# A change to a kernel

A Trainium2 kernel in raw Bass. Each change is traced through the code before it is run; then its result is given, and at the end why.

## The inputs

The reference program's inputs, by name, type and shape:

~~~text
x: float32 [8, 128, 256]
ctx_512: float32 [8, 128, 64]
L0_attn_in_proj_w: float32 [1024, 256]
L0_attn_conv_w: float32 [512, 4]
L0_attn_x_proj_w: float32 [160, 512]
L0_attn_dt_proj_w: float32 [512, 128]
L0_attn_dt_proj_b: float32 [512]
L0_attn_A_log: float32 [512, 16]
L0_attn_D: float32 [512]
L0_attn_out_proj_w: float32 [256, 512]
L0_xattn_Wq: float32 [2048, 256]
L0_xattn_w_kc_q: float32 [16, 128, 192]
L0_xattn_w_kc_kv: float32 [16, 128, 64]
L0_xattn_W_qr: float32 [16, 192, 64]
L0_xattn_W_kr: float32 [16, 64, 64]
L0_xattn_Wo: float32 [256, 2048]
L0_ffn_w_up: float32 [512, 256]
L0_ffn_w_down: float32 [256, 512]
~~~

## The kernel

This version passes the check below. Parts that the changes do not touch are left out, as marked.

~~~python
from contextlib import ExitStack
import numpy as np
import concourse.bass as bass
from concourse import mybir
F32 = mybir.dt.float32
BF16 = mybir.dt.bfloat16
ALU = mybir.AluOpType
ACT = mybir.ActivationFunctionType
AX = mybir.AxisListType
P = 128
T = 8
DM = 256
DI = 512
NST = 16
CONV = 4
RANK = 128
NH = 16
DQ = 192
HQ = DQ // 2
DC = 64
FF = 512
TOK = T * P
KM = DM // P
CI = DI // P
SA = 2
AG = NST // SA
NA = 4
RING = 4
DRING = 8
G = 4
HG = NH // G
QC = HG * HQ // P
LN_EPS = 1e-5
Q_EPS = 1e-5
QB = 127.0
ROUND = 1.5 * 2.0 ** 23
# ... lines 37 to 39 left out
def need(eng, sem, count):
    if isinstance(count, int) and count <= 0:
        return
    eng.wait_ge(sem, count)
def decoder_layer(nc, x_fm, x_rows, wx, wz, conv_w, w_xp, w_dt, b_dt, a_log, d_skip, w_out,
                  w_q, w_kcq, w_qr, w_kr, w_kckv, w_o, ctx_kv, w_up, w_dn,
                  ident_c, rope_q, rope_kv, had, out, zs_dram, ud_dram, x1_dram):
    with ExitStack() as stack:
        def sb(name, shape, dt=F32):
            return stack.enter_context(nc.sbuf_tensor(name, shape, dt))
        def sem(name):
            return stack.enter_context(nc.semaphore(name))
        ps = stack.enter_context(nc.psum_tensor("ps", [P, 8, 512], F32))
        Mw = sb("Mw", [P, KM, 2, NH * HQ])
        Nw = sb("Nw", [P, G, 2, 4, P])
        Pw = sb("Pw", [P, NH // 2, DM])
        ident = sb("ident", [P, P])
        identb = sb("identb", [P, P], BF16)
        ones = sb("ones", [P, P])
        wupq = sb("wupq", [P, KM, FF], BF16)
        wdnq = sb("wdnq", [P, FF // P, DM], BF16)
        kv_eo = sb("kv_eo", [P, T, 2, P])
        kv_rows = sb("kv_rows", [P, T, DC])
        x1T = sb("x1T", [P, KM, TOK])
        w_out_s = sb("w_out_s", [P, CI, DM])
        reg_a = sb("reg_a", [P, 9216])
        reg_b = sb("reg_b", [P, 12288])
        reg_c = sb("reg_c", [P, 8192])
        diag = sb("diag", [P, DRING, P])
        yT = sb("yT", [P, CI, P])
        x_t = sb("x_t", [P, DM])
        zs_t = sb("zs_t", [P, DI])
        ud_t = sb("ud_t", [P, DI])
        x1 = sb("x1", [P, DM])
        bc = sb("bc", [P, T, 2 * NST])
        convw_s = sb("convw_s", [P, CI, CONV])
        bdt_s = sb("bdt_s", [P, CI])
        dsk_s = sb("dsk_s", [P, CI])
        rkv_s = sb("rkv_s", [P, 2, DC])
        small = sb("small", [P, 64])
        fsum, wsc, rws = small[:, 0:2], small[:, 2:4], small[:, 4:6]
        neghalf = small[:, 6:7]
        stats, aggr = small[:, 8:14], small[:, 14:16]
        veps, rstd = small[:, 16:17], small[:, 17:18]
        negm = small[:, 20:28].rearrange("p (b h) -> p b h", b=2)
        sums = small[:, 28:36].rearrange("p (b h) -> p b h", b=2)
        rsum = small[:, 36:40]
# ... lines 87 to 97 left out
        U = reg_b[:, 0:4096].rearrange("p (c n) -> p c n", c=CI)
        E = reg_b[:, 4096:8192].rearrange("p (c n) -> p c n", c=CI)
        RX = reg_b[:, 8192:12288].rearrange("p (c n) -> p c n", c=CI)
        xT = reg_c[:, 0:2048].rearrange("p (k n) -> p k n", k=KM)
        wx_s = reg_c[:, 2048:3072].rearrange("p (k n) -> p k n", k=KM)
        wz_s = reg_c[:, 3072:4096].rearrange("p (k n) -> p k n", k=KM)
        dtr = reg_c[:, 4096:5120]
        wxp_s = reg_c[:, 5120:5760].rearrange("p (c n) -> p c n", c=CI)
        zs_st = reg_c[:, 6144:8192].rearrange("p (b n) -> p b n", b=2)
        wdt_s = zs_t[:, :]
        bcT = x_t[:, :]
        diag_d = ud_t[:, :].rearrange("p (c n) -> p c n", c=CI)
        squares = [x1T[:, 0, :], x1T[:, 1, :]] + [
            Pw[:, 4 * i:4 * i + 4, :].rearrange("p a m -> p (a m)") for i in range(2)]
        ud_st = Nw[:, :, :, :, :].rearrange("p g a c n -> p (g a c n)").rearrange(
            "p (c t n) -> p c t n", c=CI, t=T)
        kv_flat = kv_eo[:, :, :, :].rearrange("p t e n -> p (t e n)")
        wup_raw, wdn_raw = kv_flat[:, 0:1024], kv_flat[:, 1024:2048]
        kvdup = diag[:, :, :]
        ctx_s = yT[:, :, :].rearrange("p c n -> p (c n)").rearrange("p (t d) -> p t d", t=T)
        Abc = reg_a[:, 0:NST * DI].rearrange("p (n d) -> p n d", n=NST)
        H = reg_b[:, 0:NST * DI].rearrange("p (n d) -> p n d", n=NST)
        dA = reg_b[:, 8192:12288].rearrange("p (b n d) -> p b n d", b=RING, n=SA)
        delta_r = reg_c[:, 0:4096].rearrange("p (t d) -> p t d", t=T)
        du_r = reg_c[:, 4096:8192].rearrange("p (t d) -> p t d", t=T)
        ropeq_s = reg_a[:, 0:1536].rearrange("p (w a c n) -> p w a c n", w=2, a=2, c=QC)
        had_s = reg_a[:, 1536:1536 + P]
        x2_new = reg_a[:, 1792:1792 + DM]
        off = [0]
        def carve(n):
            off[0] += n
            return reg_b[:, off[0] - n:off[0]]
        pc = carve(1536).rearrange("p (b a c n) -> p b a c n", b=2, a=2, c=QC)
        psn = carve(1536).rearrange("p (b a c n) -> p b a c n", b=2, a=2, c=QC)
        rq = carve(1536).rearrange("p (b a c n) -> p b a c n", b=2, a=2, c=QC)
        qk = carve(512).rearrange("p (b i n) -> p b i n", b=2, i=2)
        prob = carve(1024).rearrange("p (b h n) -> p b h n", b=2, h=HG)
        probT = carve(1024).rearrange("p (b h n) -> p b h n", b=2, h=HG)
        kv_step = carve(64)
        ctxT = carve(1024).rearrange("p (i n) -> p i n", i=NH // 2)
        x1r = carve(256)
        xpre2 = carve(256)
        x2 = carve(256)
        x2T = carve(256).rearrange("p (k n) -> p k n", k=KM)
        qf = carve(512)
        hr = carve(512)
        hT = carve(512).rearrange("p (k n) -> p k n", k=FF // P)
        x3 = carve(256)
        xh = carve(256)
        qb16 = carve(256).bitcast(BF16)
        qT16 = carve(256).bitcast(BF16).rearrange("p (k n) -> p k n", k=FF // P)
        names = ("xT xT2 wx wz small1 xp a1 a2 a3 ffw ctx consts wout abc0 abc1 abc2 abc3").split()
        ld = {n: sem("ld_" + n) for n in names}
        pe_job = sem("pe_job")
        act_free = sem("act_free")
        dve_free = sem("dve_free")
        tap3 = sem("tap3"); conv_s = sem("conv_s"); silu_s = sem("silu_s")
        abs_s = sem("abs_s"); exp_s = sem("exp_s")
        soft_s = sem("soft_s"); sqr_s = sem("sqr_s")
        delta_s = sem("delta_s"); du_s = sem("du_s"); diagd_s = sem("diagd_s")
        z_out = [sem(f"z_out{i}") for i in range(2)]; ud_out = sem("ud_out")
        kvp = sem("kvp"); kv_ready = sem("kv_ready")
        nzero = sem("nzero"); wzero = sem("wzero"); kvzero = sem("kvzero"); cst = sem("cst")
        ffs = sem("ffs"); ffq = sem("ffq")
        abc_s = sem("abc_s")
        dve_passed = sem("dve_passed"); pool_passed = sem("pool_passed"); act_passed = sem("act_passed")
        arg_s = sem("arg_s"); da_s = sem("da_s"); dah_s = sem("dah_s"); h_s = sem("h_s")
        diag_s = sem("diag_s"); y_s = sem("y_s")
        st_x = sem("st_x"); st_z = sem("st_z"); st_u = sem("st_u")
        y2_s = sem("y2_s"); yTm = sem("yTm"); yTe = sem("yTe")
        op_s = sem("op_s"); ln1 = sem("ln1"); rs1 = sem("rs1"); x1_s = sem("x1_s")
        x1Tm = sem("x1Tm"); x1Te = sem("x1Te"); x1_out = sem("x1_out")
        ld_rope = sem("ld_rope"); ld_had = sem("ld_had")
        xa_s = sem("xa_s"); ropem = sem("ropem"); radd = sem("radd"); qmm = sem("qmm")
        qev = sem("qev"); smm = sem("smm"); mx = sem("mx"); pexp = sem("pexp"); ptm = sem("ptm")
        pte = sem("pte"); cxm = sem("cxm"); rcp = sem("rcp")
        nrm = sem("nrm"); kvs_s = sem("kvs_s"); cte = sem("cte")
        st_x1 = sem("st_x1"); om = sem("om"); ln2 = sem("ln2"); rs2 = sem("rs2"); x2_s = sem("x2_s")
        t5m = sem("t5m"); t5e = sem("t5e"); t6m = sem("t6m"); q1c = sem("q1c"); q1_s = sem("q1_s")
        t7m = sem("t7m"); t7e = sem("t7e"); t8m = sem("t8m"); relu_s = sem("relu_s"); sq_s = sem("sq_s")
        t9m = sem("t9m"); t9e = sem("t9e"); t10m = sem("t10m"); q2c = sem("q2c"); q2_s = sem("q2_s")
        t11m = sem("t11m"); t11e = sem("t11e"); xr_s = sem("xr_s")
        t12m = sem("t12m"); ln3 = sem("ln3"); rs3 = sem("rs3")
        x3_s = sem("x3_s"); out_s = sem("out_s"); deq_s = sem("deq_s")
        lev_s = sem("lev_s"); lev2_s = sem("lev2_s"); xh_s = sem("xh_s")
        def row(kind, *cs):
            return [(kind, c) for c in cs]
        def turns(*cs):
            return [(kind, c) for c in cs for kind in ("TDELTA", "TDU")]
        jobs = row("X", *range(CI)) + row("Z", 0, 1) + row("FF", 0) + row("DTR", 0)
        jobs += row("DT", *range(CI)) + row("BC", 0) + row("UD", *range(CI)) + row("BCT", 0) + row("M", 0, 1, 2, 3)
        jobs += row("Z", 2, 3) + row("M", 4, 5, 6, 7)
        jobs += row("KV", 0) + turns(0) + row("N", *range(QC)) + turns(1, 2, 3) + row("P", 0, 1)
        by_act = ("Z", "DTR", "N", "P", "TDELTA", "TDU", "UD")
        pos = {job: j for j, job in enumerate(jobs)}
        freed = {}
        tally = {"act": 0, "dve": 0}
        for kind, c in jobs:
            who = "act" if kind in by_act else "dve"
            tally[who] += 1
            freed[(kind, c)] = (who, tally[who])
        def pair(job):
            return ps[:, 2 * (pos[job] % 4):2 * (pos[job] % 4) + 2, :]
        def flat(job):
            return pair(job).rearrange("p a n -> p (a n)")
        def query_products(p, i):
            h = 2 * p + i
            return (Mw[:, :, :, h * HQ:(h + 1) * HQ],
                    pair(("M", p))[:, i, 0:2 * DQ].rearrange("p (k a j) -> p k a j", k=KM, a=2))
        block = stack.enter_context(nc.Block())
        @block.sync
        def _(sp):
            sp.dma_start(wx_s, wx).then_inc(ld["wx"], 16)
            sp.dma_start(xT[:, :, 0:512], x_fm[:, :, 0:512]).then_inc(ld["xT"], 16)
            sp.dma_start(xT[:, :, 512:TOK], x_fm[:, :, 512:TOK]).then_inc(ld["xT2"], 16)
            sp.dma_start(convw_s[:, :, :], conv_w).then_inc(ld["small1"], 16)
            sp.dma_start(bdt_s[:, :], b_dt).then_inc(ld["small1"], 16)
            sp.dma_start(dsk_s[:, :], d_skip).then_inc(ld["small1"], 16)
            sp.dma_start(wz_s, wz).then_inc(ld["wz"], 16)
            sp.dma_start(ident[:, :], ident_c).then_inc(ld["consts"], 16)
            sp.dma_start(wxp_s, w_xp).then_inc(ld["xp"], 16)
            sp.dma_start(wdt_s, w_dt).then_inc(ld["xp"], 16)
            sp.dma_start(ctx_s, ctx_kv).then_inc(ld["ctx"], 16)
            sp.dma_start(rkv_s[:, :, :], rope_kv).then_inc(ld["ctx"], 16)
            sp.dma_start(wup_raw, w_up).then_inc(ld["ffw"], 16)
            sp.dma_start(wdn_raw, w_dn).then_inc(ld["ffw"], 16)
            sp.dma_start(wq_s, w_q).then_inc(ld["a1"], 16)
            sp.dma_start(kcq_s, w_kcq).then_inc(ld["a1"], 16)
            sp.dma_start(w_out_s[:, :, :], w_out).then_inc(ld["wout"], 16)
            def store_gates(p):
                sp.wait_ge(act_free, freed[("Z", p)][1])
                sp.dma_start(zs_dram[2 * p:2 * p + 2].rearrange("t b d -> b t d"),
                             zs_st[:, p % 2, :].rearrange("p (t d) -> p t d", t=2)).then_inc(z_out[p % 2], 16)
# ... lines 231 to 238 left out
            sp.wait_ge(pe_job, pos[("M", NH // 2 - 1)] + 1)
            sp.dma_start(wqr_s[0:DC], w_qr).then_inc(ld["a2"], 16)
            sp.dma_start(wkr_s[0:DC], w_kr).then_inc(ld["a2"], 16)
            sp.dma_start(wo_s, w_o).then_inc(ld["a3"], 16)
            sp.dma_start(kckv_s, w_kckv).then_inc(ld["a3"], 16)
# ... lines 244 to 251 left out
            def stage(t):
                need(sp, y_s, NST * t)
                sp.dma_start(ud_t[:, :], ud_dram[t]).then_inc(st_u, 16)
                need(sp, yTm, t)
                sp.dma_start(zs_t[:, :], zs_dram[t]).then_inc(st_z, 16)
                need(sp, op_s, t)
                sp.dma_start(x_t[:, :], x_rows[t]).then_inc(st_x, 16)
            def store_x1(t):
                sp.wait_ge(x1_s, t + 1)
                sp.dma_start(x1_dram[t], x1[:, :]).then_inc(x1_out, 16)
# ... lines 262 to 272 left out
            def stage_x1(t):
                need(sp, ln2, 4 * t - 3)
                if isinstance(t, int) and t == 0:
                    sp.wait_ge(xa_s, 1)
                sp.dma_start(x1r, x1_dram[t]).then_inc(st_x1, 16)
            def store(t):
                sp.wait_ge(x3_s, t + 1)
                sp.dma_start(out[t], x3).then_inc(out_s, 16)
# ... lines 281 to 287 left out
        def _(pe):
            def mm(o, l, r, start=True, stop=True):
                return pe.matmul(o, l, r, start=start, stop=stop)
            waited = set()
            def once(s, n):
                if (s.name, n) not in waited:
                    waited.add((s.name, n))
                    pe.wait_ge(s, n)
            for j, job in enumerate(jobs):
                kind, c = job
                if j >= 4:
                    who, n = freed[jobs[j - 4]]
                    pe.wait_ge(act_free if who == "act" else dve_free, n)
                o = pair(job)
                of = flat(job)
# ... lines 303 to 324 left out
                elif kind == "BCT":
                    pe.wait_ge(dve_free, freed[("BC", 0)][1])
                    once(ld["consts"], 16)
                    for i in range(2):
# ... lines 329 to 348 left out
                elif kind == "FF":
                    pe.wait_ge(ffs, 2)
                    pe.wait_ge(cst, 2)
                    last = mm(of[:, 0:2], ones[:, :], fsum)
                elif kind == "UD":
# ... lines 354 to 385 left out
            Y = ps[:, 4, :]
            def state_sum(t, n):
                if n == 0:
                    need(pe, y2_s, t)
                pe.wait_ge(diag_s, NST * t + n + 1)
                pe.wait_ge(h_s, NST * t + n + 1)
                last = mm(Y, diag[:, n % DRING, :], H[:, n, :], n == 0, False)
                if n == NST - 1:
                    pe.wait_ge(st_u, 16 * (t + 1))
                    last = mm(Y, ident[:, :], ud_t[:, :], False, True)
                last.then_inc(y_s, 1)
            def turn_y(t):
                pe.wait_ge(y2_s, t + 1)
                for c in range(CI):
                    last = pe.transpose(ps[:, 5, c * P:(c + 1) * P], zs_t[:, c * P:(c + 1) * P], ident[:, :])
                last.then_inc(yTm, 1)
            def out_proj(t):
                pe.wait_ge(st_x, 16 * (t + 1))
                need(pe, x1_s, t)
                mm(ps[:, 6, 0:DM], ident[:, :], x_t[:, :], True, False)
                pe.wait_ge(yTe, t + 1)
                for c in range(CI):
                    last = mm(ps[:, 6, 0:DM], yT[:, c, :], w_out_s[:, c, :], False, c == CI - 1)
                last.then_inc(op_s, 1)
            def turn_x1(t):
                pe.wait_ge(x1_s, t + 1)
                for k in range(KM):
                    last = pe.transpose(ps[:, 7, k * P:(k + 1) * P], x1[:, k * P:(k + 1) * P], ident[:, :])
                last.then_inc(x1Tm, 1)
# ... lines 415 to 426 left out
            def project(t, g):
                k = G * t + g
                if g == 0:
                    pe.wait_ge(x1Te, t + 1)
                need(pe, ropem, k)
                for ab in range(2):
                    for c in range(QC):
                        col = (QC * g + c) * P
                        for kk in range(KM):
                            last = mm(ps[:, ab, c * P:(c + 1) * P], Mw[:, kk, ab, col:col + P],
                                      x1T[:, kk, bass.ts(t, P)], kk == 0, kk == KM - 1)
                last.then_inc(xa_s, 1)
            def to_latent(k, g):
                pe.wait_ge(radd, k + 1)
                need(pe, qev, k)
                Q = ps[:, 2, :]
                for ab in range(2):
                    q = rq[:, g % 2, ab]
                    mm(Q[:, 0:P], Nw[:, g, ab, 0, :], q[:, 0, :], ab == 0, False)
                    mm(Q[:, P:2 * P], Nw[:, g, ab, 3, :], q[:, 2, :], False, False)
                    mm(Q[DC:P, 0:P], Nw[:, g, ab, 1, DC:P], q[:, 1, :], False, ab == 1)
                    last = mm(Q[0:DC, P:2 * P], Nw[:, g, ab, 2, 0:DC], q[:, 1, :], False, ab == 1)
                last.then_inc(qmm, 1)
            def scores(k, t, g):
                pe.wait_ge(qev, k + 1)
                need(pe, pexp, k)
                for i in range(2):
                    last = mm(ps[:, 3, i * 256:(i + 1) * 256], qk[:, g % 2, i, :],
                              kv_eo[:, bass.ds(t, 1), :, :].rearrange("p t e n -> p (t e n)"))
                last.then_inc(smm, 1)
            def turn_prob(k, g):
                pe.wait_ge(nrm, k + 1)
                need(pe, pte, k)
                for h in range(HG):
                    last = pe.transpose(ps[:, 4, h * P:(h + 1) * P], prob[:, g % 2, h, :], ident[:, :])
                last.then_inc(ptm, 1)
            def context(k, t, g):
                pe.wait_ge(pte, k + 1)
                need(pe, cte, k)
                if g == 0:
                    pe.wait_ge(kvs_s, t + 1)
                for i in range(HG // 2):
                    for e in range(2):
                        last = mm(ps[e * DC:(e + 1) * DC, 5, i * P:(i + 1) * P], kv_step, probT[:, g % 2, 2 * i + e, :])
                last.then_inc(cxm, 1)
            tail = ps[:, 6, :]
            tail16 = tail.bitcast(BF16)
            def merge_heads(t):
                pe.wait_ge(cte, G * t + G)
                need(pe, ln2, 4 * t - 3)
                for i in range(NH // 2):
                    last = mm(ps[:, 7, 0:DM], ctxT[:, i, :], Pw[:, i, :], i == 0, i == NH // 2 - 1)
                last.then_inc(om, 1)
            def ffn(t, step):
                if step == 5:
                    pe.wait_ge(xh_s, t + 1)
                    need(pe, ln3, 4 * t - 3)
                    for k in range(KM):
                        last = pe.transpose(tail[:, k * P:(k + 1) * P], xh[:, k * P:(k + 1) * P], ident[:, :])
                    last.then_inc(t5m, 1)
                elif step == 6:
                    pe.wait_ge(t5e, t + 1)
                    for k in range(KM):
                        last = mm(tail[:, k * P:(k + 1) * P], x2T[:, k, :], had_s)
                    last.then_inc(t6m, 1)
                elif step == 7:
                    pe.wait_ge(q1_s, t + 1)
                    for k in range(KM):
                        last = pe.transpose(tail16[:, k * P:(k + 1) * P], qb16[:, k * P:(k + 1) * P],
                                            identb[:, :])
# ... lines 497 to 518 left out
                elif step == 12:
# ... lines 520 to 522 left out
                    last.then_inc(t12m, 1)
            def slots(t, proj, merge, ff, lag=True, scan_end=False):
                for g in range(G):
                    k = G * t + g
                    places = [{0: 7, 2: 8}, {0: 9, 2: 10}, {2: 11, 4: 12}, {0: 5, 2: 6}][g]
                    def ffn_at(place):
                        if place in places and (merge if g == 3 else ff):
                            ffn(t - 1 if g == 3 else t - 2, places[place])
                    if proj:
                        project(t, g)
                    if scan_end and g == 0:
                        turn_y(T - 1)
                        out_proj(T - 1)
                    if scan_end and g == 1:
                        turn_x1(T - 1)
                    if merge and g == 2:
                        merge_heads(t - 1)
                    ffn_at(0)
                    if (lag or g >= 1) and (proj or g < 1):
                        to_latent(k - 1, (g - 1) % G)
                    ffn_at(1)
                    if (lag or g >= 2) and (proj or g < 2):
                        turn_prob(k - 2, (g - 2) % G)
                    ffn_at(2)
                    if (lag or g >= 1) and (proj or g < 1):
                        scores(k - 1, t if g >= 1 else t - 1, (g - 1) % G)
                    ffn_at(3)
                    if (lag or g >= 2) and (proj or g < 2):
                        context(k - 2, t if g >= 2 else t - 1, (g - 2) % G)
                    ffn_at(4)
            pe.wait_ge(cst, 3)
            slots(0, True, False, False, lag=False, scan_end=True)
            pe.wait_ge(ld_had, 16)
# ... lines 556 to 561 left out
        def _(act):
            def take(job):
                act.wait_ge(pe_job, pos[job] + 1)
# ... lines 565 to 569 left out
            for c in range(CI):
                act.wait_ge(dve_free, freed[("X", c)][1])
                act.activation(U[:, c, :], U[:, c, :], ACT.Silu).then_inc(silu_s, 1)
            def gates(p):
                take(("Z", p))
                if p >= 2:
                    act.wait_ge(z_out[p % 2], 16)
                act.activation(zs_st[:, p % 2, :], flat(("Z", p)), ACT.Silu).then_inc(act_free, 1)
            gates(0)
            gates(1)
            take(("DTR", 0))
            act.activation(dtr, flat(("DTR", 0)), ACT.Copy).then_inc(act_free, 1)
            for c in range(CI):
                take(("DT", c))
                act.activation(E[:, c, :], flat(("DT", c)), ACT.Abs, bias=bdt_s[:, c:c + 1]).then_inc(abs_s, 1)
            def squares_of(c):
                act.wait_ge(abs_s, c + 1)
                act.activation(E[:, c, :], E[:, c, :], ACT.Exp, scale=-1.0).then_inc(exp_s, 1)
                act.wait_ge(exp_s, c + 1)
                for i in range(len(LOG1P)):
                    if c >= 1:
                        act.wait_ge(soft_s, 5 * (c - 1) + (5 if i == 0 else i + 1))
                    act.activation(squares[i], E[:, c, :], ACT.Square, bias=shift[:, i:i + 1]).then_inc(sqr_s, 1)
            def turned(kind, c):
                dst = {"TDELTA": delta_r, "TDU": du_r}.get(kind)
                dst = ud_st[:, c] if kind == "UD" else dst[:, :, c * P:(c + 1) * P]
                take((kind, c))
                act.activation(dst, flat((kind, c)).rearrange("p (t n) -> p t n", t=T),
                               ACT.Copy).then_inc(act_free, 1)
            def exp_of_a(i):
                act.wait_ge(ld[f"abc{i}"], 16)
                v = Abc[:, i * NA:(i + 1) * NA, :]
                act.activation(v, v, ACT.Exp).then_inc(abc_s, 1)
            def decay(t, n):
                act.wait_ge(arg_s, AG * (t - 1) + n // SA + 1)
                act.wait_ge(h_s, NST * t + n + 1 - RING)
                act.activation(ps[:, n % RING, :], dA[:, n // SA % RING, n % SA, :], ACT.Exp,
                               scale=-1.0).then_inc(da_s, 1)
            def diagonal(t, n):
                need(act, y_s, NST * t + n + 1 - DRING)
                act.sem_inc(act_passed, 1)
                s = NST + n
                act.activation(diag[:, n % DRING, :], ident[:, :], ACT.Copy,
                               scale=bc[:, bass.ds(t, 1), s:s + 1].rearrange("p t n -> p (t n)")
                               ).then_inc(diag_s, 1)
            act.wait_ge(cst, 1)
            squares_of(0)
            for c in range(CI):
# ... lines 618 to 625 left out
            turned("TDU", 0)
            act.wait_ge(nzero, 1)
            nv = Nw[:, :, :, :, :].rearrange("p g a c n -> p (g a) c n")
            lo, hi = slice(0, DC), slice(DC, P)
# ... lines 630 to 632 left out
            for c in range(QC):
                if c == 1:
                    squares_of(3)
                take(("N", c))
                src = flat(("N", c)).rearrange("p (x n) -> p x n", n=P)
                for (p0, p1), tile, dst, frm in pieces[c]:
                    last = act.activation(nv[p0:p1, :, tile, dst], src[p0:p1, :, frm], ACT.Copy)
                last.then_inc(act_free, 1)
            for c in range(1, CI):
                turned("TDELTA", c)
                turned("TDU", c)
            act.wait_ge(dve_free, freed[("KV", 0)][1])
            for n in range(DRING):
                diagonal(0, n)
            for q in range(2):
                take(("P", q))
                act.activation(Pw[:, 4 * q:4 * q + 4, :].rearrange("p a m -> p (a m)"),
                               flat(("P", q)), ACT.Copy).then_inc(act_free, 1)
            def take_y(t):
                act.wait_ge(yTm, t + 1)
                need(act, op_s, t)
                act.activation(yT[:, :, :].rearrange("p c n -> p (c n)"), ps[:, 5, :], ACT.Copy).then_inc(yTe, 1)
            def take_x1(t):
                act.wait_ge(x1Tm, t + 1)
                act.activation(x1T[:, :, bass.ts(t, P)],
                               ps[:, 7, 0:DM].rearrange("p (k n) -> p k n", k=KM), ACT.Copy).then_inc(x1Te, 1)
            for i in range(NST // NA):
                exp_of_a(i)
                for n in range(2):
                    diagonal(0, DRING + 2 * i + n)
            with act.Fori(1, T) as t:
                for n in range(NST):
                    decay(t, n)
                    diagonal(t, n)
                    if n == 5:
                        take_y(t - 1)
                take_x1(t - 1)
            take_y(T - 1)
            take_x1(T - 1)
            def take_q(k, g):
                act.wait_ge(qmm, k + 1)
                need(act, smm, k - 1)
                act.activation(qk[:, g % 2].rearrange("p i n -> p (i n)"), ps[:, 2, 0:256], ACT.Copy).then_inc(qev, 1)
            def soft(k, g):
                act.wait_ge(mx, k + 1)
                need(act, ptm, k - 1)
                for h in range(HG):
                    last = act.activation(prob[:, g % 2, h, :], ps[:, 3, h * P:(h + 1) * P], ACT.Exp,
                                          bias=negm[:, g % 2, h:h + 1], accum_out=sums[:, g % 2, h:h + 1])
                last.then_inc(pexp, 1)
            def take_prob(k, g):
                act.wait_ge(ptm, k + 1)
                need(act, cxm, k - 1)
                act.activation(probT[:, g % 2].rearrange("p h n -> p (h n)"), ps[:, 4, :], ACT.Copy).then_inc(pte, 1)
            def take_ctx(k, t, g):
                act.wait_ge(cxm, k + 1)
                if g == 0:
                    need(act, om, t)
                act.activation(ctxT[:, 2 * g:2 * g + 2, :].rearrange("p i n -> p (i n)"), ps[:, 5, 0:256],
                               ACT.Copy).then_inc(cte, 1)
            tail = ps[:, 6, :]
            tail16 = tail.bitcast(BF16)
            def ffn(t, step):
                if step == 5:
                    act.wait_ge(t5m, t + 1)
                    act.activation(x2T.rearrange("p k n -> p (k n)"), tail[:, 0:256], ACT.Copy).then_inc(t5e, 1)
                elif step == 9:
                    act.wait_ge(t9m, t + 1)
                    act.activation(hT.rearrange("p k n -> p (k n)"), tail, ACT.Copy).then_inc(t9e, 1)
                elif step == 7:
                    act.wait_ge(t7m, t + 1)
                    act.activation(qT16[:, 0:KM, :].rearrange("p k n -> p (k n)"), tail16[:, 0:256],
                                   ACT.Copy).then_inc(t7e, 1)
                elif step == 8:
                    act.wait_ge(t8m, t + 1)
# ... lines 708 to 711 left out
                elif step == 11:
                    act.wait_ge(t11m, t + 1)
                    act.activation(qT16.rearrange("p k n -> p (k n)"), tail16[:, 0:512], ACT.Copy).then_inc(t11e, 1)
            def slots(t, proj, merge, ff, lag=True):
                for g in range(G):
                    k = G * t + g
                    if ff and g == 1:
                        ffn(t - 2, 9)
                    if ff and g == 0:
                        ffn(t - 2, 7)
                    if merge and g == 3:
                        ffn(t - 1, 5)
                    if (lag or g >= 1) and (proj or g < 1):
                        take_q(k - 1, (g - 1) % G)
                    if (lag or g >= 2) and (proj or g < 2):
                        take_prob(k - 2, (g - 2) % G)
                    if ff and g == 0:
                        ffn(t - 2, 8)
                    if ff and g == 2:
                        ffn(t - 2, 11)
                    if (lag or g >= 2) and (proj or g < 2):
                        take_ctx(k - 2, t if g >= 2 else t - 1, (g - 2) % G)
                    if (lag or g >= 1) and (proj or g < 1):
                        soft(k - 1, (g - 1) % G)
            slots(0, True, False, False, lag=False)
# ... lines 737 to 742 left out
        def _(pool):
            for i, (a, _) in enumerate(LOG1P):
                pool.memset(shift[:, i:i + 1], -a)
            pool.memset(neghalf, -0.5).then_inc(cst, 1)
            pool.memset(ones[:, :], 1.0).then_inc(cst, 1)
            pool.wait_ge(ld["consts"], 16)
            pool.tensor_copy(identb[:, :], ident[:, :]).then_inc(cst, 1)
            pool.wait_ge(ld["small1"], 48)
            for c in range(CI):
                pool.tensor_scalar(diag_d[:, c, :], ident[:, :], dsk_s[:, c:c + 1], None, ALU.mult).then_inc(diagd_s, 1)
            pool.wait_ge(ld["ctx"], 32)
            hd = DC // 2
            cos = rkv_s[:, 0:1, :].to_broadcast([P, T, DC])
            pool.tensor_tensor(kv_rows[:, :, :], ctx_s, cos, ALU.mult).then_inc(kvp, 1)
            v = kvdup[:, :, 0:DC]
            pool.tensor_tensor(v[:, :, 0:hd], ctx_s[:, :, hd:DC],
                               rkv_s[:, 1:2, 0:hd].to_broadcast([P, T, hd]), ALU.mult).then_inc(kvp, 1)
            pool.tensor_tensor(v[:, :, hd:DC], ctx_s[:, :, 0:hd],
                               rkv_s[:, 1:2, hd:DC].to_broadcast([P, T, hd]), ALU.mult).then_inc(kvp, 1)
            pool.wait_ge(kvp, 3)
            pool.tensor_tensor(kv_rows[:, :, :], kv_rows[:, :, :], v, ALU.add).then_inc(kvp, 1)
            pool.wait_ge(kvp, 4)
            for e in range(2):
                pool.tensor_copy(kvdup[:, :, e * DC:(e + 1) * DC], kv_rows[:, :, :]).then_inc(kv_ready, 1)
            pool.wait_ge(ffq, 2)
            pool.memset(kv_eo[:, :, :, :], 0.0).then_inc(kvzero, 1)
            def delta_u(c):
                pool.wait_ge(soft_s, 5 * c + 5)
                pool.wait_ge(dve_free, freed[("DT", c)][1])
                pool.tensor_tensor(RX[:, c, :], RX[:, c, :], E[:, c, :], ALU.add).then_inc(delta_s, 1)
                pool.wait_ge(delta_s, c + 1)
                pool.tensor_tensor(E[:, c, :], RX[:, c, :], U[:, c, :], ALU.mult).then_inc(du_s, 1)
            delta_u(0)
            pool.wait_ge(ud_out, 16 * CI)
            pool.memset(Nw[:, :, :, :, :], 0.0).then_inc(nzero, 1)
            pool.wait_ge(pe_job, pos[("M", NH // 2 - 1)] + 1)
            pool.wait_ge(nzero, 1)
            pool.memset(reg_a[DC:P, 0:4096], 0.0).then_inc(wzero, 1)
            pool.wait_ge(wzero, 1)
            delta_u(1)
            delta_u(2)
            def arg(t, g):
                pool.wait_ge(abc_s, g * SA // NA + 1)
                pool.wait_ge(h_s, NST * t + SA * (g + 1 - RING))
                pool.sem_inc(pool_passed, 1)
                pool.tensor_tensor(dA[:, g % RING], delta_r[:, bass.ds(t, 1), :].to_broadcast([P, SA, DI]),
                                   Abc[:, g * SA:(g + 1) * SA, :], ALU.mult).then_inc(arg_s, 1)
            def rstd_of(v, r, s, n, o):
                pool.wait_ge(s, n)
                pool.tensor_tensor(r, v, neghalf, ALU.pow).then_inc(o, 1)
# ... lines 793 to 798 left out
            def rope_sum(k, g):
                pool.wait_ge(ropem, k + 1)
                need(pool, qmm, k - 1)
                pool.tensor_tensor(rq[:, g % 2].rearrange("p a c n -> p (a c n)"),
                                   pc[:, g % 2].rearrange("p a c n -> p (a c n)"),
                                   psn[:, g % 2].rearrange("p a c n -> p (a c n)"), ALU.add).then_inc(radd, 1)
            def keep_x2(t):
                pool.wait_ge(x2_s, t + 1)
                need(pool, ln3, 4 * t - 3)
                pool.sem_inc(pool_passed, 1)
                pool.tensor_copy(x2, x2_new).then_inc(xr_s, 1)
            def step_kv(t):
                need(pool, cxm, G * t)
                pool.sem_inc(pool_passed, 1)
                pool.tensor_copy(kv_step, kv_rows[:, bass.ds(t, 1), :].rearrange("p t d -> p (t d)")).then_inc(kvs_s, 1)
            def slots(t, proj, merge, ff):
                for g in range(G):
                    if proj and g == 2:
                        step_kv(t)
                    if merge and g == 3:
                        keep_x2(t - 1)
                    if proj:
                        rope_sum(G * t + g, g)
                    if merge and g == 2:
                        rstd_of(veps2, rstd2, ln2, 4 * t, rs2)
                    if ff and g == 2:
                        rstd_of(veps2, rstd2, ln3, 4 * t - 4, rs3)
            slots(0, True, False, False)
            slots(1, True, True, False)
            with pool.Fori(2, T) as t:
# ... lines 829 to 832 left out
        def _(dve):
            def take(job):
                dve.wait_ge(pe_job, pos[job] + 1)
            n_conv = 0
            for c in range(CI):
                dve.wait_ge(tap3, c + 1)
                take(("X", c))
                xin = flat(("X", c))
                for back in range(1, CONV):
                    lag = back * P
# ... lines 843 to 849 left out
                    else:
                        ins.then_inc(dve_free, 1)
            dve.wait_ge(ld["ffw"], 32)
            dve.tensor_reduce(fsum[:, 0:1], wup_raw, AX.X, ALU.add, apply_absolute_value=True).then_inc(ffs, 1)
            dve.tensor_reduce(fsum[:, 1:2], wdn_raw, AX.X, ALU.add, apply_absolute_value=True).then_inc(ffs, 1)
            take(("FF", 0))
            dve.tensor_scalar(wsc, flat(("FF", 0))[:, 0:2], 1.0 / (FF * DM), Q_EPS, ALU.mult,
                              ALU.max).then_inc(dve_free, 1)
            dve.wait_ge(dve_free, freed[("FF", 0)][1])
            dve.reciprocal(rws, wsc).then_inc(ffs, 1)
            dve.wait_ge(ffs, 3)
            n = 3
            for i, (raw, dst) in enumerate(((wup_raw, wupq[:, :, :]), (wdn_raw, wdnq[:, :, :]))):
                dve.tensor_scalar(raw, raw, rws[:, i:i + 1], -1.0, ALU.mult, ALU.max).then_inc(ffs, 1)
                dve.wait_ge(ffs, n + 1)
                dve.tensor_scalar(raw, raw, 1.0, ROUND, ALU.min, ALU.add).then_inc(ffs, 1)
                dve.wait_ge(ffs, n + 2)
                dve.tensor_scalar(dst.rearrange("p k n -> p (k n)"), raw, -ROUND, None, ALU.add).then_inc(ffq, 1)
                n += 2
            def take_query_products(p):
                take(("M", p))
                for i in range(2):
                    last = dve.tensor_copy(*query_products(p, i))
                last.then_inc(dve_free, 1)
            def softplus(c):
                acc = squares[0]
                for i, (_, b) in enumerate(LOG1P):
                    dve.wait_ge(sqr_s, len(LOG1P) * c + i + 1)
                    if i == 0:
                        dve.tensor_scalar(acc, acc, b * b, LOG1P_LEAD, ALU.add, ALU.mult).then_inc(soft_s, 1)
                    else:
                        dve.scalar_tensor_tensor(acc, squares[i], b * b, acc, ALU.add, ALU.mult).then_inc(soft_s, 1)
                    dve.wait_ge(soft_s, 5 * c + i + 1)
                dve.tensor_tensor(E[:, c, :], E[:, c, :], acc, ALU.mult).then_inc(soft_s, 1)
            for c in range(CI):
                dve.wait_ge(abs_s, c + 1)
                dve.tensor_scalar(RX[:, c, :], flat(("DT", c)), bdt_s[:, c:c + 1], 0.0, ALU.add,
                                  ALU.max).then_inc(dve_free, 1)
            take(("BC", 0))
            dve.tensor_copy(bcT, flat(("BC", 0))[:, 0:2 * P]).then_inc(dve_free, 1)
            softplus(0)
            take(("BCT", 0))
            dve.tensor_copy(bc[:, :, :].rearrange("p (j i) n -> p i j n", i=2),
                            flat(("BCT", 0))[:, 0:2 * P].rearrange("p (i j n) -> p i j n", i=2, n=2 * NST)
                            ).then_inc(dve_free, 1)
            for p in range(4):
                take_query_products(p)
            softplus(1)
            for p in range(4, NH // 2):
                take_query_products(p)
            take(("KV", 0))
            dve.wait_ge(kvzero, 1)
            src = flat(("KV", 0)).rearrange("p (t n) -> p t n", t=T)
            dve.tensor_copy(kv_eo[0:DC, :, 0, :], src[0:DC])
            dve.tensor_copy(kv_eo[DC:P, :, 1, :], src[DC:P]).then_inc(dve_free, 1)
            softplus(2)
            softplus(3)
            dve.wait_ge(soft_s, 5 * CI)
            dve.wait_ge(delta_s, CI - 1)
            dve.tensor_tensor(RX[:, CI - 1, :], RX[:, CI - 1, :], E[:, CI - 1, :], ALU.add).then_inc(delta_s, 1)
            dve.wait_ge(delta_s, CI)
            dve.wait_ge(du_s, CI - 1)
            dve.tensor_tensor(E[:, CI - 1, :], RX[:, CI - 1, :], U[:, CI - 1, :], ALU.mult).then_inc(du_s, 1)
            dve.wait_ge(act_free, freed[("TDU", CI - 1)][1])
            def state_decay(t, n):
                dve.wait_ge(da_s, NST * (t - 1) + n + 1)
                dve.tensor_tensor(ps[:, n % RING, :], ps[:, n % RING, :], H[:, n, :], ALU.mult).then_inc(dah_s, 1)
            def state_add(t, n):
                du = du_r[:, bass.ds(t, 1), :].rearrange("p t d -> p (t d)")
                b = bc[:, bass.ds(t, 1), n:n + 1].rearrange("p t n -> p (t n)")
                if isinstance(t, int) and t == 0:
                    dve.tensor_scalar(H[:, n, :], du, b, None, ALU.mult).then_inc(h_s, 1)
                    return
                dve.wait_ge(dah_s, NST * (t - 1) + n + 1)
                dve.wait_ge(y_s, NST * (t - 1) + n + 1)
                dve.scalar_tensor_tensor(H[:, n, :], du, b, ps[:, n % RING, :], ALU.mult, ALU.add).then_inc(h_s, 1)
            def gate(t):
                dve.wait_ge(y_s, NST * t + NST)
                dve.wait_ge(st_z, 16 * (t + 1))
                dve.tensor_tensor(zs_t[:, :], ps[:, 4, :], zs_t[:, :], ALU.mult).then_inc(y2_s, 1)
            def center(chain, start, xin, st, ag, ve):
                dve.bn_stats(st, xin).then_inc(chain, 1)
                dve.wait_ge(chain, start + 1)
                dve.sem_inc(dve_passed, 1)
                dve.bn_aggr(ag, st).then_inc(chain, 1)
                dve.wait_ge(chain, start + 2)
                dve.tensor_scalar(ve, ag[:, 1:2], LN_EPS, None, ALU.add).then_inc(chain, 1)
            def norm1_stats(t):
                dve.wait_ge(op_s, t + 1)
                center(ln1, 3 * t, ps[:, 6, 0:DM], stats, aggr, veps)
            def norm1(t):
                dve.wait_ge(rs1, t + 1)
                need(dve, x1_out, 16 * t)
                need(dve, x1Tm, t)
                dve.tensor_scalar(x1[:, :], ps[:, 6, 0:DM], aggr[:, 0:1], rstd, ALU.subtract,
                                  ALU.mult).then_inc(x1_s, 1)
# ... lines 946 to 956 left out
                        norm1_stats(t - 1)
                    elif n == 11:
                        norm1(t - 1)
            def rope(k, g):
                dve.wait_ge(xa_s, k + 1)
                need(dve, radd, k - 1)
                v = ps[:, 0:2, 0:QC * P].rearrange("p a (c n) -> p a c n", c=QC)
                dve.tensor_tensor(pc[:, g % 2], v, ropeq_s[:, 0], ALU.mult)
                dve.tensor_tensor(psn[:, g % 2, ::-1], v, ropeq_s[:, 1], ALU.mult).then_inc(ropem, 1)
            def row_max(k, g):
                dve.wait_ge(smm, k + 1)
                need(dve, pexp, k - 1)
                dve.tensor_reduce(negm[:, g % 2], ps[:, 3, :].rearrange("p (h n) -> p h n", h=HG), AX.X,
                                  ALU.max, negate=True).then_inc(mx, 1)
            def normalize(k, g):
                dve.wait_ge(pexp, k + 1)
                dve.reciprocal(rsum, sums[:, g % 2]).then_inc(rcp, 1)
                dve.wait_ge(rcp, k + 1)
                dve.tensor_tensor(prob[:, g % 2], prob[:, g % 2], rsum.unsqueeze(2).to_broadcast([P, HG, P]),
                                  ALU.mult).then_inc(nrm, 1)
            tail = ps[:, 6, :]
            def norm2(t):
                dve.wait_ge(st_x1, 16 * (t + 1))
                dve.wait_ge(om, t + 1)
                need(dve, x3_s, t - 1)
# ... lines 982 to 990 left out
                dve.tensor_tensor(xh[:, P:DM], x2_new[:, 0:P], x2_new[:, P:DM], ALU.subtract).then_inc(xh_s, 1)
            def quantize(t, n, src, m, inv, de, w, chain, done):
                root = float(np.sqrt(n))
                dve.tensor_reduce(m, src, AX.X, ALU.max, apply_absolute_value=True).then_inc(chain, 1)
                dve.wait_ge(chain, 5 * t + 1)
                dve.tensor_scalar(m, m, Q_EPS * root, 1.0 / QB, ALU.max, ALU.mult).then_inc(chain, 1)
# ... lines 997 to 999 left out
                dve.wait_ge(chain, 5 * t + 3)
                dve.tensor_scalar(qf[:, 0:n], src, inv, -QB, ALU.mult, ALU.max).then_inc(chain, 1)
                dve.wait_ge(chain, 5 * t + 4)
                dve.tensor_scalar(qf[:, 0:n], qf[:, 0:n], QB, ROUND, ALU.min, ALU.add).then_inc(chain, 1)
# ... lines 1004 to 1027 left out
            def norm3(t):
                dve.wait_ge(ln3, 4 * t + 1)
                center(ln3, 4 * t + 1, xpre2, stats2, aggr2, veps2)
                dve.wait_ge(rs3, t + 1)
                need(dve, out_s, 16 * t)
                dve.tensor_scalar(x3, xpre2, aggr2[:, 0:1], rstd2, ALU.subtract, ALU.mult).then_inc(x3_s, 1)
            def slots(t, proj, merge, ff, lag=True, scan_end=False):
                for g in range(G):
                    k = G * t + g
                    if (lag or g >= 2) and (proj or g < 2):
                        normalize(k - 2, (g - 2) % G)
                    if proj:
                        rope(k, g)
                    if scan_end and g == 0:
                        norm1_stats(T - 1)
                        norm1(T - 1)
                    if merge and g == 2:
                        norm2(t - 1)
                    if merge and g == 3:
                        ffn(t - 1, 6)
                    if ff and g == 1:
                        ffn(t - 2, 10)
                    if (lag or g >= 1) and (proj or g < 1):
                        row_max(k - 1, (g - 1) % G)
                    if ff and g == 0:
                        ffn(t - 2, 9)
                    if ff and g == 2:
                        ffn(t - 2, 12, t if merge else T)
                        norm3(t - 2)
# ... lines 1057 to 1064 left out
def _rope_tables(length, dim):
    inv = (np.float32(1.0) / np.power(np.float32(10000.0), np.arange(0, dim, 2, dtype=np.float32)
                                      / np.float32(dim))).astype(np.float32)
    f = np.arange(length, dtype=np.float32)[:, None] * inv[None, :]
    return (np.repeat(np.sin(f), 2, axis=-1).astype(np.float32),
            np.repeat(np.cos(f), 2, axis=-1).astype(np.float32))
def _hadamard(n):
    h = np.ones((1, 1), np.float32)
    while h.shape[0] < n:
        h = np.block([[h, h], [h, -h]])
    return h.astype(np.float32)
def _tiles(a):
    k, n = a.shape
    return np.ascontiguousarray(a.reshape(k // P, P, n).transpose(1, 0, 2))
# ... lines 1079 to 1092 left out
def kernel(**inputs):
# ... lines 1094 to 1124 left out
    args = [nc.dram_tensor(n, v.shape, F32, kind="ExternalInput").ap() for n, v in arrays.items()]
    args.append(nc.dram_tensor("out", (T, P, DM), F32, kind="ExternalOutput").ap())
    args += [nc.dram_tensor(n, (T, P, w), F32, kind="Internal").ap()
# ... lines 1128 to 1132 left out
~~~

## The check

Each version is built for the chip and then run in the instruction-level simulator with its race detector on. The run must end, and the outputs must be finite and agree with the reference within bounds. A version can fail by a data race, a semaphore race, a deadlock, NaN or inf, wrong values, a read of memory that it has not written, or a refusal by the build. The simulator fills memory that was never written with NaN and refuses most reads of bytes that still belong to an earlier tile. The race detector takes semaphore waits and drains, with what follows from them, as order. Queue order serves between TensorE's matmuls and transposes, except in the row-tile case below; on another engine it does not order a compute instruction's write after an earlier compute instruction's read, whatever the distance. It also counts as data races, when nothing orders them, two engines on one PSUM bank and 32-partition quadrant, reads included; two matmuls from different row tiles of one tiling mode into one bank and quadrant; and two Pool instructions in which different Q7 cores both read or both write the same 16 partitions, the cores being counted from each operand's start partition. A wait on an engine's compute instruction covers its earlier compute instructions. Most reads of SBUF or PSUM bytes last written under another tensor's name are refused, padding included.

## Change 1, to the kernel above

~~~diff
--- before.py
+++ after.py
@@ -58,7 +58,8 @@
         ones = sb("ones", [P, P])
         wupq = sb("wupq", [P, KM, FF], BF16)
         wdnq = sb("wdnq", [P, FF // P, DM], BF16)
-        kv_eo = sb("kv_eo", [P, T, 2, P])
+        kvT = sb("kvT", [P, T, P])
+        ff_raw = sb("ff_raw", [P, KM * FF])
         kv_rows = sb("kv_rows", [P, T, DC])
         x1T = sb("x1T", [P, KM, TOK])
         w_out_s = sb("w_out_s", [P, CI, DM])
@@ -111,8 +112,7 @@
             Pw[:, 4 * i:4 * i + 4, :].rearrange("p a m -> p (a m)") for i in range(2)]
         ud_st = Nw[:, :, :, :, :].rearrange("p g a c n -> p (g a c n)").rearrange(
             "p (c t n) -> p c t n", c=CI, t=T)
-        kv_flat = kv_eo[:, :, :, :].rearrange("p t e n -> p (t e n)")
-        wup_raw, wdn_raw = kv_flat[:, 0:1024], kv_flat[:, 1024:2048]
+        wup_raw, wdn_raw = kvT[:, :, :].rearrange("p t n -> p (t n)"), ff_raw[:, :]
         kvdup = diag[:, :, :]
         ctx_s = yT[:, :, :].rearrange("p c n -> p (c n)").rearrange("p (t d) -> p t d", t=T)
         Abc = reg_a[:, 0:NST * DI].rearrange("p (n d) -> p n d", n=NST)
@@ -134,6 +134,7 @@
         prob = carve(1024).rearrange("p (b h n) -> p b h n", b=2, h=HG)
         probT = carve(1024).rearrange("p (b h n) -> p b h n", b=2, h=HG)
         kv_step = carve(64)
+        kvT_step = carve(P)
         ctxT = carve(1024).rearrange("p (i n) -> p i n", i=NH // 2)
         x1r = carve(256)
         xpre2 = carve(256)
@@ -157,7 +158,7 @@
         delta_s = sem("delta_s"); du_s = sem("du_s"); diagd_s = sem("diagd_s")
         z_out = [sem(f"z_out{i}") for i in range(2)]; ud_out = sem("ud_out")
         kvp = sem("kvp"); kv_ready = sem("kv_ready")
-        nzero = sem("nzero"); wzero = sem("wzero"); kvzero = sem("kvzero"); cst = sem("cst")
+        nzero = sem("nzero"); wzero = sem("wzero"); cst = sem("cst")
         ffs = sem("ffs"); ffq = sem("ffq")
         abc_s = sem("abc_s")
         dve_passed = sem("dve_passed"); pool_passed = sem("pool_passed"); act_passed = sem("act_passed")
@@ -171,7 +172,7 @@
         xa_s = sem("xa_s"); ropem = sem("ropem"); radd = sem("radd"); qmm = sem("qmm")
         qev = sem("qev"); smm = sem("smm"); mx = sem("mx"); pexp = sem("pexp"); ptm = sem("ptm")
         pte = sem("pte"); cxm = sem("cxm"); rcp = sem("rcp")
-        nrm = sem("nrm"); kvs_s = sem("kvs_s"); cte = sem("cte")
+        nrm = sem("nrm"); kvs_s = sem("kvs_s"); kts_s = sem("kts_s"); cte = sem("cte")
         st_x1 = sem("st_x1"); om = sem("om"); ln2 = sem("ln2"); rs2 = sem("rs2"); x2_s = sem("x2_s")
         t5m = sem("t5m"); t5e = sem("t5e"); t6m = sem("t6m"); q1c = sem("q1c"); q1_s = sem("q1_s")
         t7m = sem("t7m"); t7e = sem("t7e"); t8m = sem("t8m"); relu_s = sem("relu_s"); sq_s = sem("sq_s")
@@ -204,6 +205,8 @@
             h = 2 * p + i
             return (Mw[:, :, :, h * HQ:(h + 1) * HQ],
                     pair(("M", p))[:, i, 0:2 * DQ].rearrange("p (k a j) -> p k a j", k=KM, a=2))
+        scores_of = ps[:, 2:4, 0:256].rearrange("p e (i n) -> p e i n", i=2)
+        latents_of = ps[:, 5, 256:512]
         block = stack.enter_context(nc.Block())
         @block.sync
         def _(sp):
@@ -439,7 +442,8 @@
             def to_latent(k, g):
                 pe.wait_ge(radd, k + 1)
                 need(pe, qev, k)
-                Q = ps[:, 2, :]
+                need(pe, cte, k - 1)
+                Q = latents_of
                 for ab in range(2):
                     q = rq[:, g % 2, ab]
                     mm(Q[:, 0:P], Nw[:, g, ab, 0, :], q[:, 0, :], ab == 0, False)
@@ -450,9 +454,12 @@
             def scores(k, t, g):
                 pe.wait_ge(qev, k + 1)
                 need(pe, pexp, k)
+                if g == 0:
+                    pe.wait_ge(kts_s, t + 1)
                 for i in range(2):
-                    last = mm(ps[:, 3, i * 256:(i + 1) * 256], qk[:, g % 2, i, :],
-                              kv_eo[:, bass.ds(t, 1), :, :].rearrange("p t e n -> p (t e n)"))
+                    for e in range(2):
+                        r = slice(e * DC, (e + 1) * DC)
+                        last = mm(scores_of[:, e, i, :], qk[r, g % 2, i, :], kvT_step[r, :])
                 last.then_inc(smm, 1)
             def turn_prob(k, g):
                 pe.wait_ge(nrm, k + 1)
@@ -672,12 +679,12 @@
             def take_q(k, g):
                 act.wait_ge(qmm, k + 1)
                 need(act, smm, k - 1)
-                act.activation(qk[:, g % 2].rearrange("p i n -> p (i n)"), ps[:, 2, 0:256], ACT.Copy).then_inc(qev, 1)
+                act.activation(qk[:, g % 2].rearrange("p i n -> p (i n)"), latents_of, ACT.Copy).then_inc(qev, 1)
             def soft(k, g):
                 act.wait_ge(mx, k + 1)
                 need(act, ptm, k - 1)
                 for h in range(HG):
-                    last = act.activation(prob[:, g % 2, h, :], ps[:, 3, h * P:(h + 1) * P], ACT.Exp,
+                    last = act.activation(prob[:, g % 2, h, :], scores_of[:, h % 2, h // 2, :], ACT.Exp,
                                           bias=negm[:, g % 2, h:h + 1], accum_out=sums[:, g % 2, h:h + 1])
                 last.then_inc(pexp, 1)
             def take_prob(k, g):
@@ -764,8 +771,6 @@
             pool.wait_ge(kvp, 4)
             for e in range(2):
                 pool.tensor_copy(kvdup[:, :, e * DC:(e + 1) * DC], kv_rows[:, :, :]).then_inc(kv_ready, 1)
-            pool.wait_ge(ffq, 2)
-            pool.memset(kv_eo[:, :, :, :], 0.0).then_inc(kvzero, 1)
             def delta_u(c):
                 pool.wait_ge(soft_s, 5 * c + 5)
                 pool.wait_ge(dve_free, freed[("DT", c)][1])
@@ -811,8 +816,14 @@
                 need(pool, cxm, G * t)
                 pool.sem_inc(pool_passed, 1)
                 pool.tensor_copy(kv_step, kv_rows[:, bass.ds(t, 1), :].rearrange("p t d -> p (t d)")).then_inc(kvs_s, 1)
+            def step_kT(t):
+                need(pool, smm, G * t)
+                pool.sem_inc(pool_passed, 1)
+                pool.tensor_copy(kvT_step, kvT[:, bass.ds(t, 1), :].rearrange("p t n -> p (t n)")).then_inc(kts_s, 1)
             def slots(t, proj, merge, ff):
                 for g in range(G):
+                    if proj and g == 1:
+                        step_kT(t)
                     if proj and g == 2:
                         step_kv(t)
                     if merge and g == 3:
@@ -898,10 +909,8 @@
             for p in range(4, NH // 2):
                 take_query_products(p)
             take(("KV", 0))
-            dve.wait_ge(kvzero, 1)
-            src = flat(("KV", 0)).rearrange("p (t n) -> p t n", t=T)
-            dve.tensor_copy(kv_eo[0:DC, :, 0, :], src[0:DC])
-            dve.tensor_copy(kv_eo[DC:P, :, 1, :], src[DC:P]).then_inc(dve_free, 1)
+            dve.wait_ge(ffq, 2)
+            dve.tensor_copy(kvT[:, :, :].rearrange("p t n -> p (t n)"), flat(("KV", 0))).then_inc(dve_free, 1)
             softplus(2)
             softplus(3)
             dve.wait_ge(soft_s, 5 * CI)
@@ -966,7 +975,7 @@
             def row_max(k, g):
                 dve.wait_ge(smm, k + 1)
                 need(dve, pexp, k - 1)
-                dve.tensor_reduce(negm[:, g % 2], ps[:, 3, :].rearrange("p (h n) -> p h n", h=HG), AX.X,
+                dve.tensor_reduce(negm[:, g % 2].rearrange("p (i e) -> p e i", e=2), scores_of, AX.X,
                                   ALU.max, negate=True).then_inc(mx, 1)
             def normalize(k, g):
                 dve.wait_ge(pexp, k + 1)
~~~

### Trace

1. Hunks in order.
- `kv_eo` [P,T,2,P] becomes `kvT` [P,T,P] and `ff_raw` [P,1024].
- `wup_raw` is now a view of `kvT`, and `wdn_raw` a view of `ff_raw`.
- `kvT_step = carve(P)` goes between `kv_step` and `ctxT`, moving every later carve by 128 words.
- `kvzero` goes and `kts_s` comes.
- `scores_of` is banks 2 and 3, columns 0:256; `latents_of` is bank 5, columns 256:512.
- `to_latent` targets bank 5 and gains `need(pe, cte, k - 1)`.
- `scores` becomes four K=64 matmuls and waits on `kts_s`.
- `take_q`, `soft` and `row_max` read the new places.
- Pool loses `wait_ge(ffq, 2)` and the `kv_eo` memset, and gains `step_kT` at g == 1.
- DVE's KV evacuation is one copy behind `ffq`.

2. Space. `kv_eo` held 8192 bytes per partition; `kvT` plus `ff_raw` hold 4096 + 4096, so the net is zero. Carve offsets: 4608 after `rq`, 5120, 6144, 7168 after `probT`, 7232 after `kv_step`, 7360 after `kvT_step`, 8384 after `ctxT`, 8640, 8896, 9152, 9408, 9920, 10432, 10944, 11200, 11456, 11712, 11968 after `qT16`. `reg_b` has 12288 words, so everything fits. The semaphore count is unchanged.

3. Raw weights. `KM * FF` = 1024 and `FF // P * DM` = 1024, so both views match the old shapes. Does the KV copy into `kvT` race with DVE's own reads of `wup_raw`? The last such read is the third `tensor_scalar`, which increments `ffq`; `dve.wait_ge(ffq, 2)` stands directly before the KV copy. The reads by `tensor_reduce` and the first two `tensor_scalar` are earlier on DVE and covered by that wait. The names agree, since `wup_raw` and `kvT` are one tensor.

4. KV copy. `flat(("KV", 0))` is [P,1024] and so is the view of `kvT`. All 128 partitions are written; `kvdup` doubles the latent rows, and the old code took `src[0:DC]` and `src[DC:P]` from the same halves. There is still one `dve_free` increment, so the `freed` counts hold.

5. What did the removed Pool block order? DVE's `wait_ge(kvzero, 1)` implied that Pool's kv copies had finished. ACT's `diagonal(0, n)` overwrites `diag`, alias `kvdup`, after `act.wait_ge(dve_free, freed[("KV", 0)][1])`. That follows PE's KV job, which reads `kvdup`; its wait on `kv_ready` lies in omitted lines and is not altered. `ctx_s`, alias `yT`, is read by Pool before `kv_ready`, hence also before the first `take_y`. The later `memset(reg_a[DC:P...])`, whose cores count from partition 64, keeps its own `nzero` and `wzero` waits.

6. `kvT_step` against the scan. Words 7232:7360 lie in `H[:, 14]` (7168:7680). Does `step_kT(0)` at g == 1 overwrite H while it is still read? `need(pool, smm, 0)` emits nothing. Before it, Pool ran `rope_sum(0, 0)`, which waits `ropem` >= 1. DVE's `rope(0, 0)` waits `xa_s` >= 1, signalled by `project(0, 0)`, issued after all `state_sum` calls. The Trainium skill's TensorE page says matmuls start and end in program order, so PE's reads of H have ended. DVE's reads and writes of H precede `rope` and are covered by `ropem`. The write is ordered. Pool's read of `kvT` follows DVE's KV copy by the same `ropem` chain.

7. The moved carves: `ctxT` 7360:8384 and `x1r` 8384:8640 now start in other parts of H and dA. `ctxT` is first written after `cxm` >= 1, far past `xa_s`. `x1r`'s first DMA waits `xa_s` >= 1. dA's last ACT reads come before `da_s`, then `dah_s`, `h_s` and PE's `diag_s`/`h_s` waits, so `xa_s` covers them too.

8. `step_kT` over the loop. For t = 1 Pool waits `smm` >= 4, so scores 0 to 3 have read the old step. Scores 3 is issued in PE slot 4; scores 4 in slot 5 waits `kts_s` >= 2. For t = 7 the values are `smm` >= 28 and `kts_s` >= 8. The last tail slot runs scores 31 with g = 3, needing no new step. Can Pool block a producer? Scores 4t-1 needs `qev` 4t, so `radd` 4t, which is `rope_sum(4t-1)`, earlier on Pool. It also needs `pexp` 4t-1, from work in slots up to 4t-1. Rope sum 4t+1, issued after `step_kT`, serves `to_latent(4t+1)` in slot 4t+2. No cycle appears. `sem_inc(pool_passed, 1)` has no printed waiter.

9. Bank 5, shared by latents and contexts. PE slot K runs `to_latent(K-1)`, `turn_prob(K-2)`, `scores(K-1)`, `context(K-2)`. Can `to_latent` write while ACT reads contexts? In slot 3, `to_latent(2)` waits `cte` >= 1, and only context 0 (slot 2) has been issued. In slot 12, `to_latent(11)` waits `cte` >= 10, covering contexts 0 to 9, the last issued in slot 11. Can `context(K-2)` write while ACT reads latents? `scores(K-1)` first waits `qev` >= K, which is `take_q(K-1)` complete. In the tail, g = 0 keeps this order and g = 1 has only a context.

10. Bank 5 before that: `turn_y(T-1)` fills it and ACT's `take_y` reads it. `out_proj(T-1)` waits `yTe` >= T in slot 0, and the first `to_latent` is in slot 1.

11. Does the new `cte` wait deadlock? `take_ctx(k-2)` sits in ACT slot k, after `take_q(k-1)`, `take_prob(k-2)` and ffn steps 8 or 11, all fed by PE slot k or earlier. PE waits for it in slot k+1. For g = 0 it needs `om` >= t, and `merge_heads(t-1)` precedes that context in its slot. The wait can always be met.

12. Flags in bank 5. The PSUM page says a `first_mm` clears bits over the bank in the written quadrants and leaves data. `to_latent`'s first matmul has M = 128 and clears all quadrants; columns 384:512 then overwrite and ab = 1 accumulates. No context falls inside this run of eight matmuls. Contexts never accumulate, and their earlier data has been evacuated.

13. Scores. e = 0 uses partitions 0:64 of `qk` and `kvT_step`, e = 1 uses 64:128; both operands start together at 0 or 64, legal row tiles. Do two row tiles meet in one bank? `scores_of[:, e, i, :]` puts e = 0 in bank 2 and e = 1 in bank 3, for both i. The second start in a bank clears only bits. `smm` on the last matmul covers the others. The zero blocks of the old `kv_eo` contributed nothing, so the products are equal.

14. Readers of banks 2 and 3. `row_max` waits `smm`, `soft` waits `mx`, and the next `scores` waits `pexp`. `row_max` reads [P,2,2,128] and reduces to [P,2,2]; the output view maps (e,i) to 2i + e. `soft` reads h % 2 = e and h // 2 = i with bias `negm[h]`. The heads agree. `take_q` copies 256 columns into `qk[:, g % 2]` as before. The scan's use of banks 2 and 3 by DVE and ACT ended before `xa_s`.

15. Weighing. The riskiest new access is `to_latent` writing the bank that ACT reads for contexts; `need(pe, cte, k - 1)` closes it, and `pe.wait_ge(qev, k + 1)` in `scores` closes the reverse. No fault was found, so the forecast is that the version should pass.

Verdict before the run: it passes the check (chance of passing: 88 in 100).

### Result

The version passed the check. It also gave the right result on a Trainium2 chip.

## Why change 1 passed

A near version failed with a data race:

~~~text
PsumBankConflict: PSUM bank conflict (core 0): PE WRITE(ps) and the earlier Activation READ(ps) both use PSUM bank 7, partitions 0-31, and nothing orders them: the earlier instruction is Activation instruction #351 and engine PE is only synchronized with Activation instructions through #347.
Prior Instruction I-1835 : ACT Activation out=[dt.float32@reg_b_set+5504:[[12288, 128], [1, 128]], dt.float32@small_set+31:[[64, 128], [1, 1]]] in=[dt.float32@ps_set+3968:[[4096, 128], [1, 128]], dt.float32@small_set+23:[[64, 128], [1, 1]], 1, 0] func=ActivationFunctionType.Exp  update:S[pexp]++1
[cut]
~~~

From that version to this one:

~~~diff
--- before.py
+++ after.py
@@ -206,5 +206,6 @@
             return (Mw[:, :, :, h * HQ:(h + 1) * HQ],
                     pair(("M", p))[:, i, 0:2 * DQ].rearrange("p (k a j) -> p k a j", k=KM, a=2))
-        scores_of = ps[:, 3:8:4, 256:512].rearrange("p e (i n) -> p e i n", i=2)
+        scores_of = ps[:, 2:4, 0:256].rearrange("p e (i n) -> p e i n", i=2)
+        latents_of = ps[:, 5, 256:512]
         block = stack.enter_context(nc.Block())
         @block.sync
@@ -442,5 +443,6 @@
                 pe.wait_ge(radd, k + 1)
                 need(pe, qev, k)
-                Q = ps[:, 2, :]
+                need(pe, cte, k - 1)
+                Q = latents_of
                 for ab in range(2):
                     q = rq[:, g % 2, ab]
@@ -678,5 +680,5 @@
                 act.wait_ge(qmm, k + 1)
                 need(act, smm, k - 1)
-                act.activation(qk[:, g % 2].rearrange("p i n -> p (i n)"), ps[:, 2, 0:256], ACT.Copy).then_inc(qev, 1)
+                act.activation(qk[:, g % 2].rearrange("p i n -> p (i n)"), latents_of, ACT.Copy).then_inc(qev, 1)
             def soft(k, g):
                 act.wait_ge(mx, k + 1)
~~~

Rule, from the check and the message: two engines on one PSUM bank and quadrant need an order between them, whatever the columns. The PSUM page states it for the chip too. The risk was where split scores and latents would live beside other traffic.

The near version put scores in banks 3 and 7. The message's ACT read at `ps_set+3968` is bank 7, column 384, in the `Exp` of `soft` that increments `pexp`. The PE write is unnamed. It is likely `merge_heads`, which writes `ps[:, 7, 0:DM]` and waits only for `cte` and `ln2`, not for the latest `pexp`: in a g == 2 slot `scores(4t)` was issued one slot earlier and its `soft` may still be reading. Columns differ, but the bank is the same.

Here `scores_of = ps[:, 2:4, 0:256]` keeps scores off bank 7; `need(pe, pexp, k)` guards PE's next score write. Vacating bank 2 sent latents to bank 5, shared with contexts. There `need(pe, cte, k - 1)` holds `to_latent` until ACT has read the earlier contexts, and `pe.wait_ge(qev, k + 1)` in `scores`, issued before that slot's `context`, covers the reverse. Dropping that `cte` wait was not run.

The trace in hindsight. The forecast was right. Step 9 decided it, with step 14 covering banks 2 and 3.

Step 8 is false at "The last tail slot runs scores 31 with g = 3": with proj false, `(proj or g < 1)` puts `scores(31)` in the tail's g == 0 slot, and a g == 1 slot with `context(31)` follows. Step 9 is false at "g = 1 has only a context": `turn_prob(31)` also runs there, in bank 4. Neither touches the verdict.

The other counts recompute correctly. Step 5 rested partly on PE's `kv_ready` wait, in left-out lines. The pass settles the `step_kT` liveness doubt and the bank 5 ordering for this check.

To carry over. When a matmul output moves to another PSUM bank, list every other engine's accesses to that bank and quadrant, at any column, and find for each the wait or drain that orders it; disjoint columns do not separate them.
